# A change to a kernel

A Trainium2 kernel in Tile. Each change is traced through the code before it is run; then its result is given, and at the end why.

## The inputs

The reference program's inputs, by name, type and shape:

~~~text
x: float32 [32, 512, 512]
adj: int32 [512, 512]
L0_gnn_W: float32 [512, 256]
L0_gnn_a: float32 [2, 256, 1]
L1_gnn_Wq: float32 [512, 512]
L1_gnn_bq: float32 [512]
L1_gnn_Wk: float32 [512, 512]
L1_gnn_bk: float32 [512]
L1_gnn_Wv: float32 [512, 512]
L1_gnn_bv: float32 [512]
L1_gnn_Wo: float32 [512, 512]
L1_gnn_bo: float32 [512]
~~~

## The kernel

This version passes the check below.

~~~python
import math
from contextlib import ExitStack
import concourse.bass as bass
import concourse.tile as tile
from concourse import mybir
from concourse.masks import make_identity
from concourse._compat import with_exitstack
F32 = mybir.dt.float32
AF = mybir.ActivationFunctionType
ALU = mybir.AluOpType
P = 128
EPS = 1e-5
ALPHA = 0.2
NEG = -1000000000.0
MASKED = -1e30
MIN_INIT = 3e38
@with_exitstack
def kernel_body(
    ctx: ExitStack,
    tc: tile.TileContext,
    x: bass.AP,
    xt: bass.AP,
    adj: bass.AP,
    w: bass.AP,
    wt: bass.AP,
    a: bass.AP,
    wqt: bass.AP,
    wkt: bass.AP,
    wvt: bass.AP,
    wot: bass.AP,
    bq: bass.AP,
    bk: bass.AP,
    bv: bass.AP,
    bo: bass.AP,
    out: bass.AP,
):
    nc = tc.nc
    B, N, F = x.shape
    F1 = w.shape[1]
    H = 8
    D = F // H
    NB = N // P
    FC = F // P
    OC = F1 // P
    NP = H // 2
    SCALE = 1.0 / math.sqrt(D)
    assert math.frexp(SCALE)[0] == 0.5 and D == 64
    const = ctx.enter_context(tc.tile_pool(name="const", bufs=1))
    io = ctx.enter_context(tc.tile_pool(name="io", bufs=1))
    act = ctx.enter_context(tc.tile_pool(name="act", bufs=1))
    prob = ctx.enter_context(tc.tile_pool(name="prob", bufs=2))
    small = ctx.enter_context(tc.tile_pool(name="small", bufs=4))
    ps_s = ctx.enter_context(tc.tile_pool(name="ps_s", bufs=3, space=bass.MemoryType.PSUM))
    ps_t = ctx.enter_context(tc.tile_pool(name="ps_t", bufs=2, space=bass.MemoryType.PSUM))
    ps_m = ctx.enter_context(tc.tile_pool(name="ps_m", bufs=3, space=bass.MemoryType.PSUM))
    ident = const.tile([P, P], F32, name="ident")
    make_identity(nc, ident)
    eps = const.tile([P, 1], F32, name="eps")
    nc.gpsimd.memset(eps, EPS)
    w_sb = const.tile([P, FC, F1 + 1], F32, name="w_sb")
    wn_sb = const.tile([P, FC, P], F32, name="wn_sb")
    mask0 = const.tile([P, NB, N], F32, name="mask0")
    mask1 = const.tile([P, NB, N], F32, name="mask1")
    wq_sb = const.tile([P, FC, F], F32, name="wq_sb")
    wk_sb = const.tile([P, FC, F], F32, name="wk_sb")
    wv_sb = const.tile([P, FC, F], F32, name="wv_sb")
    wo_sb = const.tile([P, FC, F], F32, name="wo_sb")
    bq_sb = const.tile([P, FC], F32, name="bq_sb")
    bk_sb = const.tile([P, FC], F32, name="bk_sb")
    bv_sb = const.tile([P, F], F32, name="bv_sb")
    bo_sb = const.tile([P, F], F32, name="bo_sb")
    def load_x(b):
        xt_sb = io.tile([P, FC, N], F32, name=f"xt_{b}", tag="xt")
        nc.sync.dma_start(xt_sb, xt[b].rearrange("(c p) n -> p c n", p=P))
        x_sb = io.tile([P, NB, F], F32, name=f"x_{b}", tag="x")
        nc.sync.dma_start(x_sb, x[b].rearrange("(c p) f -> p c f", p=P))
        return xt_sb, x_sb
    nc.sync.dma_start(w_sb[:, :, :F1], w.rearrange("(c p) o -> p c o", p=P))
    loaded = {0: load_x(0)}
    wt_sb = prob.tile([P, OC, F], F32, name="wt_sb", tag="e", bufs=1)
    nc.scalar.dma_start(wt_sb, wt.rearrange("(c p) f -> p c f", p=P))
    a_sb = const.tile([P, OC, 2], F32, name="a_sb")
    nc.scalar.dma_start(a_sb, a)
    adj_sb = act.tile([P, NB, N], adj.dtype, name="adj_sb", tag="x1t")
    nc.scalar.dma_start(adj_sb, adj.rearrange("(c p) n -> p c n", p=P))
    for c in range(NB):
        nc.vector.tensor_scalar(
            mask0[:, c, :], adj_sb[:, c, :], -1.0, -NEG, ALU.add, ALU.mult
        )
        nc.vector.tensor_scalar(
            mask1[:, c, :], adj_sb[:, c, :], 0.0, MASKED, ALU.is_equal, ALU.mult
        )
    for dst, src in ((wq_sb, wqt), (wk_sb, wkt), (wv_sb, wvt), (wo_sb, wot)):
        nc.scalar.dma_start(dst, src.rearrange("(c p) d -> p c d", p=P))
    nc.gpsimd.dma_start(bq_sb, bq)
    nc.gpsimd.dma_start(bk_sb, bk)
    nc.gpsimd.dma_start(bv_sb, bv.partition_broadcast(P))
    nc.gpsimd.dma_start(bo_sb, bo.partition_broadcast(P))
    pa = ps_m.tile([P, FC, 2], F32, name="pa", tag="m")
    for c in range(FC):
        for o in range(OC):
            nc.tensor.matmul(
                pa[:, c, :],
                wt_sb[:, o, c * P : (c + 1) * P],
                a_sb[:, o, :],
                start=(o == 0),
                stop=(o == OC - 1),
            )
    nc.vector.tensor_copy(w_sb[:, :, F1 : F1 + 1], pa[:, :, 0:1])
    for c in range(FC):
        nc.vector.tensor_copy(wn_sb[:, c, :], pa[:, c, 1:2].to_broadcast([P, P]))
    def matmul_f(ps, lhs, rhs):
        for c in range(FC):
            nc.tensor.matmul(ps, lhs(c), rhs(c), start=(c == 0), stop=(c == FC - 1))
    def layernorm(z, name):
        stats = small.tile([P, NB, 6], F32, name=f"stats_{name}", tag="stats")
        mv = small.tile([P, NB, 2], F32, name=f"mv_{name}", tag="mv")
        for i in range(NB):
            nc.vector.bn_stats(stats[:, i, :], z[:, i, :])
            nc.vector.bn_aggr(mv[:, i, :], stats[:, i, :])
        rstd = small.tile([P, NB], F32, name=f"rstd_{name}", tag="rstd")
        nc.scalar.activation(rstd, mv[:, :, 1], AF.Sqrt, bias=eps)
        nc.vector.reciprocal(rstd, rstd)
        for i in range(NB):
            nc.vector.tensor_scalar(
                z[:, i, :],
                z[:, i, :],
                mv[:, i, 0:1],
                rstd[:, i : i + 1],
                ALU.subtract,
                ALU.mult,
            )
    def exp_rows(p, scores, mask, total, name):
        least = small.tile([P, 1], F32, name=f"least_{name}", tag="least")
        nc.vector.tensor_tensor_reduce(
            out=p,
            in0=scores,
            in1=mask,
            scale=-1.0,
            scalar=MIN_INIT,
            op0=ALU.add,
            op1=ALU.min,
            accum_out=least,
        )
        nc.scalar.activation(p, p, AF.Exp, bias=least, scale=-1.0, accum_out=total)
    def transpose_rows(dst, src, c, name, engine):
        pt = ps_t.tile([P, NB * P], F32, name=f"pt_{name}", tag="t")
        for i in range(NB):
            nc.tensor.transpose(
                pt[:, i * P : (i + 1) * P], src[:, i, c * P : (c + 1) * P], ident
            )
        if engine == "act":
            nc.scalar.copy(dst, pt)
        else:
            nc.vector.tensor_copy(dst, pt)
    st = {}
    def layer0_scores(b):
        xt_sb, x_sb = loaded[b]
        h_sb = act.tile([P, NB, F1 + 1], F32, name=f"h_{b}", tag="h")
        z = act.tile([P, NB, F], F32, name=f"x1_{b}", tag="x1")
        for i in range(NB):
            ph = ps_m.tile([P, F1 + 1], F32, name=f"ph_{b}_{i}", tag="m")
            matmul_f(
                ph, lambda c: xt_sb[:, c, i * P : (i + 1) * P], lambda c: w_sb[:, c, :]
            )
            nc.scalar.copy(h_sb[:, i, :], ph)
            nc.gpsimd.tensor_tensor(
                z[:, i, F1:], x_sb[:, i, F1:], h_sb[:, i, :F1], ALU.add
            )
        pn = ps_m.tile([P, N], F32, name=f"pn_{b}", tag="m")
        matmul_f(pn, lambda c: wn_sb[:, c, :], lambda c: xt_sb[:, c, :])
        e = prob.tile([P, NB, N], F32, name=f"e_{b}", tag="e", bufs=1)
        total = small.tile([P, NB], F32, name=f"tot0_{b}", tag="total", bufs=6)
        for i in range(NB):
            ei = e[:, i, :]
            nc.scalar.activation(ei, pn, AF.Identity, bias=h_sb[:, i, F1 : F1 + 1])
            nc.vector.scalar_tensor_tensor(ei, ei, ALPHA, ei, ALU.mult, ALU.max)
        for i in range(NB):
            exp_rows(e[:, i, :], e[:, i, :], mask0[:, i, :], total[:, i : i + 1], f"0_{b}_{i}")
        nc.vector.reciprocal(total, total)
        st["l0", b] = h_sb, z, e, total
    def layer0_values(b):
        x_sb = loaded.pop(b)[1]
        h_sb, z, e, total = st.pop(("l0", b))
        et = prob.tile([P, NB, N], F32, name=f"et_{b}", tag="pt")
        for j in range(NB):
            transpose_rows(et[:, j, :], e, j, f"e_{b}_{j}", "act" if j % 2 else "dve")
        for i in range(NB):
            po = ps_m.tile([P, F1], F32, name=f"po_{b}_{i}", tag="m")
            for j in range(NB):
                nc.tensor.matmul(
                    po,
                    et[:, j, i * P : (i + 1) * P],
                    h_sb[:, j, :F1],
                    start=(j == 0),
                    stop=(j == NB - 1),
                )
            nc.vector.scalar_tensor_tensor(
                z[:, i, :F1], po, total[:, i : i + 1], x_sb[:, i, :F1], ALU.mult, ALU.add
            )
        layernorm(z, f"0_{b}")
        if b + 1 < B:
            loaded[b + 1] = load_x(b + 1)
        res = act.tile([P, NB, F], F32, name=f"res_{b}", tag="res", bufs=2)
        for i in range(NB):
            nc.gpsimd.tensor_tensor(res[:, i, :], z[:, i, :], bo_sb, ALU.add)
        st["x1", b] = z
        st["res", b] = res
    def transpose_x1(b):
        z = st.pop(("x1", b))
        x1t = act.tile([P, FC, N], F32, name=f"x1t_{b}", tag="x1t")
        for c in range(FC):
            transpose_rows(x1t[:, c, :], z, c, f"x1_{b}_{c}", "act" if c % 2 else "dve")
        st["x1t", b] = x1t
    def project_qk(b, hp):
        x1t = st["x1t", b]
        cols = slice(hp * P, (hp + 1) * P)
        for what, w_t, bias in (("q", wq_sb, bq_sb), ("k", wk_sb, bk_sb)):
            ps = ps_m.tile([P, N], F32, name=f"p{what}_{b}_{hp}", tag="m")
            matmul_f(ps, lambda c: w_t[:, c, cols], lambda c: x1t[:, c, :])
            t = act.tile([P, N], F32, name=f"{what}_{b}_{hp}", tag=what, bufs=3)
            if what == "q":
                nc.vector.tensor_scalar(
                    t, ps, bias[:, hp : hp + 1], SCALE, ALU.add, ALU.mult
                )
            else:
                nc.scalar.activation(t, ps, AF.Identity, bias=bias[:, hp : hp + 1])
            st[what, b, hp] = t
    def project_v(b):
        x1t = st["x1t", b]
        v = act.tile([P, NB, F], F32, name=f"v_{b}", tag="v", bufs=2)
        for i in range(NB):
            ps = ps_m.tile([P, F], F32, name=f"pv_{b}_{i}", tag="m")
            matmul_f(
                ps, lambda c: x1t[:, c, i * P : (i + 1) * P], lambda c: wv_sb[:, c, :]
            )
            nc.vector.tensor_tensor(v[:, i, :], ps, bv_sb, ALU.add)
        st["v", b] = v
    def head_scores(b, hp):
        q, k = st.pop(("q", b, hp)), st.pop(("k", b, hp))
        heads = []
        for j in range(2):
            p = prob.tile([P, NB, N], F32, name=f"p_{b}_{hp}_{j}", tag="p", bufs=4)
            total = small.tile([P, NB], F32, name=f"tot_{b}_{hp}_{j}", tag="total", bufs=6)
            heads.append((p, total))
        for i in range(NB):
            for j, (p, total) in enumerate(heads):
                rows = slice(j * D, (j + 1) * D)
                ps = ps_s.tile([P, N], F32, name=f"ps_{b}_{hp}_{i}_{j}", tag="s")
                nc.tensor.matmul(
                    ps, q[rows, i * P : (i + 1) * P], k[rows, :], start=True, stop=True
                )
                exp_rows(
                    p[:, i, :], ps, mask1[:, i, :], total[:, i : i + 1], f"{b}_{hp}_{i}_{j}"
                )
        for p, total in heads:
            nc.vector.reciprocal(total, total)
            for i in range(NB):
                nc.vector.tensor_scalar(
                    p[:, i, :], p[:, i, :], total[:, i : i + 1], None, ALU.mult
                )
        st["p", b, hp] = [p for p, _ in heads]
    def head_values(b, hp):
        v = st["v", b]
        if hp == 0:
            st["ot", b] = act.tile([P, NP, N], F32, name=f"ot_{b}", tag="ot")
        pts = []
        for j, p in enumerate(st.pop(("p", b, hp))):
            pt = prob.tile([P, NB, N], F32, name=f"pt_{b}_{hp}_{j}", tag="pt")
            for c in range(NB):
                transpose_rows(
                    pt[:, c, :], p, c, f"p_{b}_{hp}_{j}_{c}", "act" if c % 2 else "dve"
                )
            pts.append(pt)
        po = ps_m.tile([P, N], F32, name=f"pav_{b}_{hp}", tag="m")
        for j, pt in enumerate(pts):
            head = 2 * hp + j
            for c in range(NB):
                nc.tensor.matmul(
                    po[j * D : (j + 1) * D, :],
                    v[:, c, head * D : (head + 1) * D],
                    pt[:, c, :],
                    start=(c == 0),
                    stop=(c == NB - 1),
                )
        nc.scalar.copy(st["ot", b][:, hp, :], po)
    def finish(b):
        ot, res = st.pop(("ot", b)), st.pop(("res", b))
        for i in range(NB):
            ps = ps_m.tile([P, F], F32, name=f"pf_{b}_{i}", tag="m")
            matmul_f(
                ps, lambda c: ot[:, c, i * P : (i + 1) * P], lambda c: wo_sb[:, c, :]
            )
            nc.vector.tensor_tensor(res[:, i, :], ps, res[:, i, :], ALU.add)
        layernorm(res, f"1_{b}")
        nc.sync.dma_start(out[b].rearrange("(c p) f -> p c f", p=P), res)
    layer0_scores(0)
    layer0_values(0)
    transpose_x1(0)
    project_v(0)
    project_qk(0, 0)
    before = None
    for b in range(B):
        more = b + 1 < B
        for hp in range(NP):
            head_scores(b, hp)
            if hp + 1 < NP:
                project_qk(b, hp + 1)
            if before is not None:
                head_values(*before)
            before = (b, hp)
            if hp == 0 and b > 0:
                finish(b - 1)
            if more:
                if hp == 0:
                    layer0_scores(b + 1)
                elif hp == 1:
                    layer0_values(b + 1)
                elif hp == 2:
                    transpose_x1(b + 1)
                else:
                    project_v(b + 1)
                    project_qk(b + 1, 0)
    head_values(*before)
    finish(B - 1)
def kernel(
    x,
    adj,
    L0_gnn_W,
    L0_gnn_a,
    L1_gnn_Wq,
    L1_gnn_bq,
    L1_gnn_Wk,
    L1_gnn_bk,
    L1_gnn_Wv,
    L1_gnn_bv,
    L1_gnn_Wo,
    L1_gnn_bo,
):
    import numpy as np
    import concourse.bacc as bacc
    from concourse.bass_utils import run_bass_kernel_spmd
    x, adj, W, a, Wq, bq, Wk, bk, Wv, bv, Wo, bo = (
        np.asarray(v)
        for v in (
            x, adj, L0_gnn_W, L0_gnn_a, L1_gnn_Wq, L1_gnn_bq, L1_gnn_Wk, L1_gnn_bk,
            L1_gnn_Wv, L1_gnn_bv, L1_gnn_Wo, L1_gnn_bo,
        )
    )
    laid_out = {
        "x": x,
        "xt": x.transpose(0, 2, 1),
        "adj": adj,
        "w": W,
        "wt": W.T,
        "a": a.reshape(2, -1, P).transpose(2, 1, 0),
        "wqt": Wq.T,
        "wkt": Wk.T,
        "wvt": Wv.T,
        "wot": Wo.T,
        "bq": bq.reshape(-1, P).T,
        "bk": bk.reshape(-1, P).T,
        "bv": bv,
        "bo": bo,
    }
    nc = bacc.Bacc("TRN2", target_bir_lowering=False, num_devices=1)
    arrays, args = {}, []
    for name, v in laid_out.items():
        v = np.ascontiguousarray(v)
        arrays[f"in_{name}_dram"] = v
        args.append(
            nc.dram_tensor(
                f"in_{name}_dram", v.shape, mybir.dt.from_np(v.dtype), kind="ExternalInput"
            ).ap()
        )
    args.append(nc.dram_tensor("out_0_dram", x.shape, F32, kind="ExternalOutput").ap())
    with tile.TileContext(nc) as tc:
        kernel_body(tc, *args)
    r = run_bass_kernel_spmd(nc, [arrays], core_ids=[0])
    return r.results[0]["out_0_dram"]
~~~

## The check

Each version is built for the chip and then run in the instruction-level simulator with its race detector on. The run must end, and the outputs must be finite and agree with the reference within bounds. A version can fail by a data race, a semaphore race, a deadlock, NaN or inf, wrong values, a read of memory that it has not written, or a refusal by the build. The simulator fills memory that was never written with NaN and refuses most reads of bytes that still belong to an earlier tile. Tile gives a tile its slot at its first write; tiles of one tag take their slots in the order in which the code first writes them, while other ready work may be reordered; a deadlock over slots is found when the kernel is built.

## Change 1, to the kernel above

~~~diff
--- before.py
+++ after.py
@@ -6,9 +6,11 @@
 from concourse.masks import make_identity
 from concourse._compat import with_exitstack
 F32 = mybir.dt.float32
+BF16 = mybir.dt.bfloat16
 AF = mybir.ActivationFunctionType
 ALU = mybir.AluOpType
 P = 128
+G = 32
 EPS = 1e-5
 ALPHA = 0.2
 NEG = -1000000000.0
@@ -50,38 +52,38 @@
     act = ctx.enter_context(tc.tile_pool(name="act", bufs=1))
     prob = ctx.enter_context(tc.tile_pool(name="prob", bufs=2))
     small = ctx.enter_context(tc.tile_pool(name="small", bufs=4))
-    ps_s = ctx.enter_context(tc.tile_pool(name="ps_s", bufs=3, space=bass.MemoryType.PSUM))
-    ps_t = ctx.enter_context(tc.tile_pool(name="ps_t", bufs=2, space=bass.MemoryType.PSUM))
-    ps_m = ctx.enter_context(tc.tile_pool(name="ps_m", bufs=3, space=bass.MemoryType.PSUM))
+    ps_s = ctx.enter_context(tc.tile_pool(name="ps_s", bufs=4, space=bass.MemoryType.PSUM))
+    ps_m = ctx.enter_context(tc.tile_pool(name="ps_m", bufs=4, space=bass.MemoryType.PSUM))
+    ctx.enter_context(tc.manual_schedule(engines={mybir.EngineType.PE}))
     ident = const.tile([P, P], F32, name="ident")
     make_identity(nc, ident)
     eps = const.tile([P, 1], F32, name="eps")
     nc.gpsimd.memset(eps, EPS)
-    w_sb = const.tile([P, FC, F1 + 1], F32, name="w_sb")
-    wn_sb = const.tile([P, FC, P], F32, name="wn_sb")
+    w_sb = const.tile([P, FC, F1 + 2], F32, name="w_sb")
     mask0 = const.tile([P, NB, N], F32, name="mask0")
-    mask1 = const.tile([P, NB, N], F32, name="mask1")
+    mask1 = const.tile([P, NB, N], BF16, name="mask1")
     wq_sb = const.tile([P, FC, F], F32, name="wq_sb")
     wk_sb = const.tile([P, FC, F], F32, name="wk_sb")
     wv_sb = const.tile([P, FC, F], F32, name="wv_sb")
     wo_sb = const.tile([P, FC, F], F32, name="wo_sb")
     bq_sb = const.tile([P, FC], F32, name="bq_sb")
+    bqs_sb = const.tile([P, FC], F32, name="bqs_sb")
     bk_sb = const.tile([P, FC], F32, name="bk_sb")
-    bv_sb = const.tile([P, F], F32, name="bv_sb")
+    bv_sb = const.tile([P, FC], F32, name="bv_sb")
     bo_sb = const.tile([P, F], F32, name="bo_sb")
     def load_x(b):
         xt_sb = io.tile([P, FC, N], F32, name=f"xt_{b}", tag="xt")
         nc.sync.dma_start(xt_sb, xt[b].rearrange("(c p) n -> p c n", p=P))
-        x_sb = io.tile([P, NB, F], F32, name=f"x_{b}", tag="x")
+        x_sb = io.tile([P, NB, F], F32, name=f"x_{b}", tag="x", bufs=3)
         nc.sync.dma_start(x_sb, x[b].rearrange("(c p) f -> p c f", p=P))
         return xt_sb, x_sb
     nc.sync.dma_start(w_sb[:, :, :F1], w.rearrange("(c p) o -> p c o", p=P))
     loaded = {0: load_x(0)}
-    wt_sb = prob.tile([P, OC, F], F32, name="wt_sb", tag="e", bufs=1)
+    wt_sb = prob.tile([P, OC, F], F32, name="wt_sb", tag="t", bufs=3)
     nc.scalar.dma_start(wt_sb, wt.rearrange("(c p) f -> p c f", p=P))
     a_sb = const.tile([P, OC, 2], F32, name="a_sb")
     nc.scalar.dma_start(a_sb, a)
-    adj_sb = act.tile([P, NB, N], adj.dtype, name="adj_sb", tag="x1t")
+    adj_sb = prob.tile([P, NB, N], adj.dtype, name="adj_sb", tag="t", bufs=3)
     nc.scalar.dma_start(adj_sb, adj.rearrange("(c p) n -> p c n", p=P))
     for c in range(NB):
         nc.vector.tensor_scalar(
@@ -90,12 +92,14 @@
         nc.vector.tensor_scalar(
             mask1[:, c, :], adj_sb[:, c, :], 0.0, MASKED, ALU.is_equal, ALU.mult
         )
-    for dst, src in ((wq_sb, wqt), (wk_sb, wkt), (wv_sb, wvt), (wo_sb, wot)):
+    for dst, src in ((wv_sb, wvt), (wq_sb, wqt), (wk_sb, wkt), (wo_sb, wot)):
         nc.scalar.dma_start(dst, src.rearrange("(c p) d -> p c d", p=P))
     nc.gpsimd.dma_start(bq_sb, bq)
     nc.gpsimd.dma_start(bk_sb, bk)
-    nc.gpsimd.dma_start(bv_sb, bv.partition_broadcast(P))
+    with nc.allow_non_contiguous_dma(reason="512 numbers, once"):
+        nc.gpsimd.dma_start(bv_sb, bv.rearrange("(c p) -> p c", p=P))
     nc.gpsimd.dma_start(bo_sb, bo.partition_broadcast(P))
+    nc.vector.tensor_scalar(bqs_sb, bq_sb, SCALE, None, ALU.mult)
     pa = ps_m.tile([P, FC, 2], F32, name="pa", tag="m")
     for c in range(FC):
         for o in range(OC):
@@ -106,12 +110,12 @@
                 start=(o == 0),
                 stop=(o == OC - 1),
             )
-    nc.vector.tensor_copy(w_sb[:, :, F1 : F1 + 1], pa[:, :, 0:1])
-    for c in range(FC):
-        nc.vector.tensor_copy(wn_sb[:, c, :], pa[:, c, 1:2].to_broadcast([P, P]))
+    nc.vector.tensor_copy(w_sb[:, :, F1 : F1 + 2], pa)
     def matmul_f(ps, lhs, rhs):
         for c in range(FC):
             nc.tensor.matmul(ps, lhs(c), rhs(c), start=(c == 0), stop=(c == FC - 1))
+    def psum(name):
+        return ps_m.tile([P, N], F32, name=name, tag="m")
     def layernorm(z, name):
         stats = small.tile([P, NB, 6], F32, name=f"stats_{name}", tag="stats")
         mv = small.tile([P, NB, 2], F32, name=f"mv_{name}", tag="mv")
@@ -131,7 +135,7 @@
                 ALU.mult,
             )
     def exp_rows(p, scores, mask, total, name):
-        least = small.tile([P, 1], F32, name=f"least_{name}", tag="least")
+        least = small.tile([P, 1], F32, name=f"least_{name}", tag="least", bufs=8)
         nc.vector.tensor_tensor_reduce(
             out=p,
             in0=scores,
@@ -143,186 +147,247 @@
             accum_out=least,
         )
         nc.scalar.activation(p, p, AF.Exp, bias=least, scale=-1.0, accum_out=total)
-    def transpose_rows(dst, src, c, name, engine):
-        pt = ps_t.tile([P, NB * P], F32, name=f"pt_{name}", tag="t")
-        for i in range(NB):
+    def blocks_tile(name):
+        return prob.tile([P, 4, FC, NB, G], F32, name=name, tag="t", bufs=3)
+    def transpose_blocks(t, i, src):
+        nc.vector.transpose(
+            t[:, :, :, i, :].rearrange("p r c q -> p c r q"),
+            src.rearrange("p (c r k) -> p c r k", r=4, k=G),
+        )
+    def move_blocks(dst, t, ordered):
+        for g in range(4):
+            for r in range(4):
+                part, src = slice(r * G, (r + 1) * G), t[g * G : (g + 1) * G, r]
+                if ordered:
+                    nc.sync.dma_start(
+                        dst[part].rearrange("p c (i g q) -> p (c i) g q", g=4, q=G)[:, :, g],
+                        src.rearrange("p c i q -> p (c i) q"),
+                    )
+                else:
+                    nc.sync.dma_start(
+                        dst[part, :, g * P : (g + 1) * P],
+                        src.rearrange("p c i q -> p c (i q)"),
+                    )
+    def turned(pool, name, **kw):
+        return pool.tile([P, FC, N], F32, name=name, **kw)
+    st = {}
+    def l0_project(b, i):
+        xt_sb, x_sb = loaded[b]
+        if i == 0:
+            st["h", b] = act.tile([P, NB, F1 + 2], F32, name=f"h_{b}", tag="h")
+            st["x1", b] = x_sb
+        h_sb, z = st["h", b], x_sb
+        ph = ps_m.tile([P, F1 + 2], F32, name=f"ph_{b}_{i}", tag="m")
+        matmul_f(ph, lambda c: xt_sb[:, c, i * P : (i + 1) * P], lambda c: w_sb[:, c, :])
+        nc.scalar.copy(h_sb[:, i, :], ph)
+        nc.gpsimd.tensor_tensor(z[:, i, F1:], z[:, i, F1:], h_sb[:, i, :F1], ALU.add)
+    def l0_scores(b):
+        h_sb = st["h", b]
+        pn = psum(f"pn_{b}")
+        for j in range(NB):
             nc.tensor.transpose(
-                pt[:, i * P : (i + 1) * P], src[:, i, c * P : (c + 1) * P], ident
-            )
-        if engine == "act":
-            nc.scalar.copy(dst, pt)
-        else:
-            nc.vector.tensor_copy(dst, pt)
-    st = {}
-    def layer0_scores(b):
-        xt_sb, x_sb = loaded[b]
-        h_sb = act.tile([P, NB, F1 + 1], F32, name=f"h_{b}", tag="h")
-        z = act.tile([P, NB, F], F32, name=f"x1_{b}", tag="x1")
-        for i in range(NB):
-            ph = ps_m.tile([P, F1 + 1], F32, name=f"ph_{b}_{i}", tag="m")
-            matmul_f(
-                ph, lambda c: xt_sb[:, c, i * P : (i + 1) * P], lambda c: w_sb[:, c, :]
-            )
-            nc.scalar.copy(h_sb[:, i, :], ph)
-            nc.gpsimd.tensor_tensor(
-                z[:, i, F1:], x_sb[:, i, F1:], h_sb[:, i, :F1], ALU.add
-            )
-        pn = ps_m.tile([P, N], F32, name=f"pn_{b}", tag="m")
-        matmul_f(pn, lambda c: wn_sb[:, c, :], lambda c: xt_sb[:, c, :])
-        e = prob.tile([P, NB, N], F32, name=f"e_{b}", tag="e", bufs=1)
-        total = small.tile([P, NB], F32, name=f"tot0_{b}", tag="total", bufs=6)
-        for i in range(NB):
-            ei = e[:, i, :]
-            nc.scalar.activation(ei, pn, AF.Identity, bias=h_sb[:, i, F1 : F1 + 1])
-            nc.vector.scalar_tensor_tensor(ei, ei, ALPHA, ei, ALU.mult, ALU.max)
-        for i in range(NB):
-            exp_rows(e[:, i, :], e[:, i, :], mask0[:, i, :], total[:, i : i + 1], f"0_{b}_{i}")
+                pn[:, j * P : (j + 1) * P],
+                h_sb[:, j, F1 + 1 : F1 + 2].to_broadcast([P, P]),
+                ident,
+            )
+        total = small.tile([P, NB], F32, name=f"tot0_{b}", tag="total0", bufs=2)
+        t = blocks_tile(f"et_b_{b}")
+        for i0 in range(0, NB, 2):
+            e = prob.tile([P, 2, N], F32, name=f"e_{b}_{i0}", tag="p", bufs=5)
+            for i in range(i0, i0 + 2):
+                ei = e[:, i - i0, :]
+                nc.scalar.activation(
+                    ei, pn, AF.Identity, bias=h_sb[:, i, F1 : F1 + 1]
+                )
+                nc.vector.scalar_tensor_tensor(ei, ei, ALPHA, ei, ALU.mult, ALU.max)
+                exp_rows(ei, ei, mask0[:, i, :], total[:, i : i + 1], f"0_{b}_{i}")
+                transpose_blocks(t, i, ei)
         nc.vector.reciprocal(total, total)
-        st["l0", b] = h_sb, z, e, total
-    def layer0_values(b):
-        x_sb = loaded.pop(b)[1]
-        h_sb, z, e, total = st.pop(("l0", b))
-        et = prob.tile([P, NB, N], F32, name=f"et_{b}", tag="pt")
+        et = turned(prob, f"et_{b}", tag="pt", bufs=4)
+        move_blocks(et, t, True)
+        st["l0", b] = et, total
+    def l0_values(b, i):
+        h_sb, z = st["h", b], st["x1", b]
+        et, total = st["l0", b]
+        po = ps_m.tile([P, F1], F32, name=f"po_{b}_{i}", tag="m")
         for j in range(NB):
-            transpose_rows(et[:, j, :], e, j, f"e_{b}_{j}", "act" if j % 2 else "dve")
-        for i in range(NB):
-            po = ps_m.tile([P, F1], F32, name=f"po_{b}_{i}", tag="m")
-            for j in range(NB):
-                nc.tensor.matmul(
-                    po,
-                    et[:, j, i * P : (i + 1) * P],
-                    h_sb[:, j, :F1],
-                    start=(j == 0),
-                    stop=(j == NB - 1),
-                )
-            nc.vector.scalar_tensor_tensor(
-                z[:, i, :F1], po, total[:, i : i + 1], x_sb[:, i, :F1], ALU.mult, ALU.add
-            )
+            nc.tensor.matmul(
+                po, et[:, j, i * P : (i + 1) * P], h_sb[:, j, :F1], start=(j == 0), stop=(j == NB - 1)
+            )
+        nc.vector.scalar_tensor_tensor(
+            z[:, i, :F1], po, total[:, i : i + 1], z[:, i, :F1], ALU.mult, ALU.add
+        )
+        if i == NB - 1:
+            l0_end(b)
+    def l0_end(b):
+        z = st["x1", b]
+        loaded.pop(b)
         layernorm(z, f"0_{b}")
         if b + 1 < B:
             loaded[b + 1] = load_x(b + 1)
-        res = act.tile([P, NB, F], F32, name=f"res_{b}", tag="res", bufs=2)
+        t = blocks_tile(f"x1t_b_{b}")
         for i in range(NB):
-            nc.gpsimd.tensor_tensor(res[:, i, :], z[:, i, :], bo_sb, ALU.add)
-        st["x1", b] = z
-        st["res", b] = res
-    def transpose_x1(b):
-        z = st.pop(("x1", b))
-        x1t = act.tile([P, FC, N], F32, name=f"x1t_{b}", tag="x1t")
-        for c in range(FC):
-            transpose_rows(x1t[:, c, :], z, c, f"x1_{b}_{c}", "act" if c % 2 else "dve")
+            transpose_blocks(t, i, z[:, i, :])
+        x1t = turned(act, f"x1t_{b}", tag="x1t")
+        move_blocks(x1t, t, True)
         st["x1t", b] = x1t
-    def project_qk(b, hp):
+        for i in range(NB):
+            nc.gpsimd.tensor_tensor(z[:, i, :], z[:, i, :], bo_sb, ALU.add)
+    def project(b, hp, what):
         x1t = st["x1t", b]
         cols = slice(hp * P, (hp + 1) * P)
-        for what, w_t, bias in (("q", wq_sb, bq_sb), ("k", wk_sb, bk_sb)):
-            ps = ps_m.tile([P, N], F32, name=f"p{what}_{b}_{hp}", tag="m")
-            matmul_f(ps, lambda c: w_t[:, c, cols], lambda c: x1t[:, c, :])
-            t = act.tile([P, N], F32, name=f"{what}_{b}_{hp}", tag=what, bufs=3)
-            if what == "q":
-                nc.vector.tensor_scalar(
-                    t, ps, bias[:, hp : hp + 1], SCALE, ALU.add, ALU.mult
-                )
-            else:
-                nc.scalar.activation(t, ps, AF.Identity, bias=bias[:, hp : hp + 1])
-            st[what, b, hp] = t
-    def project_v(b):
+        w_t = wq_sb if what == "q" else wk_sb
+        ps = psum(f"p{what}_{b}_{hp}")
+        matmul_f(ps, lambda c: w_t[:, c, cols], lambda c: x1t[:, c, :])
+        t = act.tile([P, N], F32, name=f"{what}_{b}_{hp}", tag=what, bufs=2)
+        if what == "q":
+            nc.scalar.activation(
+                t, ps, AF.Identity, bias=bqs_sb[:, hp : hp + 1], scale=SCALE
+            )
+        else:
+            nc.scalar.activation(t, ps, AF.Identity, bias=bk_sb[:, hp : hp + 1])
+        st[what, b, hp] = t
+    def project_v(b, i):
         x1t = st["x1t", b]
-        v = act.tile([P, NB, F], F32, name=f"v_{b}", tag="v", bufs=2)
-        for i in range(NB):
-            ps = ps_m.tile([P, F], F32, name=f"pv_{b}_{i}", tag="m")
-            matmul_f(
-                ps, lambda c: x1t[:, c, i * P : (i + 1) * P], lambda c: wv_sb[:, c, :]
-            )
-            nc.vector.tensor_tensor(v[:, i, :], ps, bv_sb, ALU.add)
-        st["v", b] = v
-    def head_scores(b, hp):
-        q, k = st.pop(("q", b, hp)), st.pop(("k", b, hp))
-        heads = []
+        v = act.tile([P, F], F32, name=f"v_{b}_{i}", tag="v", bufs=7)
+        ps = psum(f"pv_{b}_{i}")
+        matmul_f(ps, lambda c: x1t[:, c, i * P : (i + 1) * P], lambda c: wv_sb[:, c, :])
+        nc.scalar.copy(v, ps)
+        st["v", b, i] = v
+    def head_scores(b, hp, i):
+        q, k = st["q", b, hp], st["k", b, hp]
+        if i == 0:
+            st["t", b, hp] = [blocks_tile(f"t_{b}_{hp}_{j}") for j in range(2)]
+            st["tot", b, hp] = small.tile(
+                [P, NB, 2], F32, name=f"tot_{b}_{hp}", tag="total", bufs=3
+            )
+        if i % 2 == 0:
+            st["pp"] = [
+                prob.tile([P, 2, N], F32, name=f"p_{b}_{hp}_{i}_{j}", tag="p", bufs=5)
+                for j in range(2)
+            ]
+        total = st["tot", b, hp]
+        pss = []
         for j in range(2):
-            p = prob.tile([P, NB, N], F32, name=f"p_{b}_{hp}_{j}", tag="p", bufs=4)
-            total = small.tile([P, NB], F32, name=f"tot_{b}_{hp}_{j}", tag="total", bufs=6)
-            heads.append((p, total))
-        for i in range(NB):
-            for j, (p, total) in enumerate(heads):
-                rows = slice(j * D, (j + 1) * D)
-                ps = ps_s.tile([P, N], F32, name=f"ps_{b}_{hp}_{i}_{j}", tag="s")
-                nc.tensor.matmul(
-                    ps, q[rows, i * P : (i + 1) * P], k[rows, :], start=True, stop=True
-                )
-                exp_rows(
-                    p[:, i, :], ps, mask1[:, i, :], total[:, i : i + 1], f"{b}_{hp}_{i}_{j}"
-                )
-        for p, total in heads:
+            rows = slice(j * D, (j + 1) * D)
+            ps = ps_s.tile([P, N], F32, name=f"ps_{b}_{hp}_{i}_{j}", tag="s")
+            nc.tensor.matmul(
+                ps, q[rows, i * P : (i + 1) * P], k[rows, :], start=True, stop=True
+            )
+            pss.append(ps)
+        for j in range(2):
+            exp_rows(
+                st["pp"][j][:, i % 2, :],
+                pss[j],
+                mask1[:, i, :],
+                total[:, i, j : j + 1],
+                f"{b}_{hp}_{i}_{j}",
+            )
+        for j in range(2):
+            transpose_blocks(st["t", b, hp][j], i, st["pp"][j][:, i % 2, :])
+        if i == NB - 1:
             nc.vector.reciprocal(total, total)
-            for i in range(NB):
-                nc.vector.tensor_scalar(
-                    p[:, i, :], p[:, i, :], total[:, i : i + 1], None, ALU.mult
-                )
-        st["p", b, hp] = [p for p, _ in heads]
+            wide = small.tile([P, NB, 2, D], F32, name=f"wide_{b}_{hp}", tag="wide", bufs=2)
+            nc.gpsimd.tensor_copy(wide, total.unsqueeze(3).to_broadcast([P, NB, 2, D]))
+            st["wide", b, hp] = wide
+            st["pt", b, hp] = []
+            for j, t in enumerate(st.pop(("t", b, hp))):
+                pt = turned(prob, f"pt_{b}_{hp}_{j}", tag="pt", bufs=4)
+                move_blocks(pt, t, False)
+                st["pt", b, hp].append(pt)
     def head_values(b, hp):
-        v = st["v", b]
-        if hp == 0:
-            st["ot", b] = act.tile([P, NP, N], F32, name=f"ot_{b}", tag="ot")
-        pts = []
-        for j, p in enumerate(st.pop(("p", b, hp))):
-            pt = prob.tile([P, NB, N], F32, name=f"pt_{b}_{hp}_{j}", tag="pt")
-            for c in range(NB):
-                transpose_rows(
-                    pt[:, c, :], p, c, f"p_{b}_{hp}_{j}_{c}", "act" if c % 2 else "dve"
-                )
-            pts.append(pt)
-        po = ps_m.tile([P, N], F32, name=f"pav_{b}_{hp}", tag="m")
-        for j, pt in enumerate(pts):
-            head = 2 * hp + j
-            for c in range(NB):
+        pts, wide = st.pop(("pt", b, hp)), st.pop(("wide", b, hp))
+        po = psum(f"pav_{b}_{hp}")
+        for c in range(NB):
+            for j in range(2):
+                head = 2 * hp + j
                 nc.tensor.matmul(
                     po[j * D : (j + 1) * D, :],
-                    v[:, c, head * D : (head + 1) * D],
-                    pt[:, c, :],
+                    st["v", b, c][:, head * D : (head + 1) * D],
+                    pts[j][:, c, :],
                     start=(c == 0),
                     stop=(c == NB - 1),
                 )
-        nc.scalar.copy(st["ot", b][:, hp, :], po)
-    def finish(b):
-        ot, res = st.pop(("ot", b)), st.pop(("res", b))
+        pr = psum(f"pr_{b}_{hp}")
         for i in range(NB):
-            ps = ps_m.tile([P, F], F32, name=f"pf_{b}_{i}", tag="m")
-            matmul_f(
-                ps, lambda c: ot[:, c, i * P : (i + 1) * P], lambda c: wo_sb[:, c, :]
-            )
-            nc.vector.tensor_tensor(res[:, i, :], ps, res[:, i, :], ALU.add)
-        layernorm(res, f"1_{b}")
-        nc.sync.dma_start(out[b].rearrange("(c p) f -> p c f", p=P), res)
-    layer0_scores(0)
-    layer0_values(0)
-    transpose_x1(0)
-    project_v(0)
-    project_qk(0, 0)
+            nc.tensor.transpose(
+                pr[:, i * P : (i + 1) * P],
+                wide[:, i, :, :].rearrange("p j d -> p (j d)"),
+                ident,
+            )
+        ot = act.tile([P, N], F32, name=f"ot_{b}_{hp}", tag="ot", bufs=5)
+        nc.scalar.copy(
+            ot.rearrange("p (i g q) -> p i g q", i=NB, g=4),
+            po.rearrange("p (g i q) -> p i g q", g=4, i=NB),
+        )
+        nc.vector.tensor_tensor(ot, ot, pr, ALU.mult)
+        st["ot", b, hp] = ot
+    def finish(b, i):
+        z = st["x1", b]
+        ps = psum(f"pf_{b}_{i}")
+        matmul_f(
+            ps, lambda c: st["ot", b, c][:, i * P : (i + 1) * P], lambda c: wo_sb[:, c, :]
+        )
+        nc.vector.tensor_tensor(z[:, i, :], ps, z[:, i, :], ALU.add)
+        if i == NB - 1:
+            layernorm(z, f"1_{b}")
+            nc.sync.dma_start(out[b].rearrange("(c p) f -> p c f", p=P), z)
+    pb = psum("pb")
+    matmul_f(pb, lambda c: bv_sb[:, c : c + 1].to_broadcast([P, P]), lambda c: wo_sb[:, c, :])
+    nc.vector.tensor_tensor(bo_sb, pb, bo_sb, ALU.add)
+    for i in range(NB):
+        l0_project(0, i)
+    l0_scores(0)
+    for i in range(NB):
+        l0_values(0, i)
+    project(0, 0, "q")
+    project(0, 0, "k")
+    for i in range(NB - 1):
+        project_v(0, i)
     before = None
     for b in range(B):
         more = b + 1 < B
+        def qk(bb, hp):
+            project(bb, hp, "q")
+            project(bb, hp, "k")
         for hp in range(NP):
-            head_scores(b, hp)
-            if hp + 1 < NP:
-                project_qk(b, hp + 1)
+            head_scores(b, hp, 0)
+            head_scores(b, hp, 1)
+            if hp == 0:
+                project_v(b, NB - 1)
+                qk(b, 1)
+            elif hp == 1:
+                if b > 0:
+                    for i in range(NB - 1):
+                        finish(b - 1, i)
+            elif hp == 2:
+                if more:
+                    for i in range(NB):
+                        l0_values(b + 1, i)
+            elif more:
+                qk(b + 1, 0)
+            head_scores(b, hp, 2)
+            head_scores(b, hp, 3)
             if before is not None:
                 head_values(*before)
             before = (b, hp)
-            if hp == 0 and b > 0:
-                finish(b - 1)
-            if more:
-                if hp == 0:
-                    layer0_scores(b + 1)
-                elif hp == 1:
-                    layer0_values(b + 1)
-                elif hp == 2:
-                    transpose_x1(b + 1)
-                else:
-                    project_v(b + 1)
-                    project_qk(b + 1, 0)
+            if hp == 0:
+                if more:
+                    for i in range(NB):
+                        l0_project(b + 1, i)
+                    l0_scores(b + 1)
+            elif hp == 1:
+                qk(b, 2)
+            elif hp == 2:
+                if b > 0:
+                    finish(b - 1, NB - 1)
+                qk(b, 3)
+            elif more:
+                for i in range(NB - 1):
+                    project_v(b + 1, i)
     head_values(*before)
-    finish(B - 1)
+    for i in range(NB):
+        finish(B - 1, i)
 def kernel(
     x,
     adj,
~~~

### Trace

1. Hunks in order.
- Constants `BF16`, `G = 32`.
- `ps_t` removed; `ps_s` 4 and `ps_m` 4 banks; `manual_schedule` on PE; `w_sb` F1+2 wide; `mask1` bf16; `bqs_sb` new; `bv_sb` [P, FC]; tag "x" bufs 3; `wt_sb`, `adj_sb` on tag "t" (3).
- Weight order, `bv` load, `bqs_sb`.
- `pa` copied whole; `psum()`.
- `least` bufs 8.
- DVE block transposes plus SBUF DMAs; layer 0 in place in `x_sb`; new tags p, pt, v, ot, wide; late normalisation; `bv` folded into `bo_sb`; new schedule.

2. Shapes. D=64, H=8 give F=512, FC=4, NP=4. `z[:, i, F1:]` added to `h[:, :F1]` gives F1=256. `head_scores` runs i=0..3 and "c r k" splits N by FC, so N=512, NB=4. PSUM: 4+4 = 8 banks; `ph` is 258 fp32, `pa` 8, all within a bank.

3. SBUF per partition, bytes.
- const: ident 512, eps 32, w_sb 4128, mask0 8192, mask1 4096, four weights 32768, four biases 128, bo 2048, a_sb 32: 51936.
- io: xt 8192, x 24576: 32768.
- act: h 4128, x1t 8192, q and k 8192, v 14336, ot 10240: 45088.
- prob: t 24576, p 20480, pt 32768: 77824.
- small: stats 384, mv 128, rstd 128, least 256, total0 64, total 96, wide 4096: 5152.
Sum 212768. The Trainium skill, "SBUF — State Buffer", gives 224 KiB less 16 KiB scratch, about 208 KiB. The margin is very small, with 32-byte padding; a further reserve could overflow it, and none is printed.

4. Block layout. `transpose_blocks` gives t[32g+a, r, c, i, q] = src_i[32g+q, 128c+32r+a], the DVE swapping 32×32 blocks. `move_blocks` ordered writes dst[32r+a, c, 128i+32g+q], the true transpose. Unordered puts that element at column 128g+32i+q. `po` then has columns (g i q), and the `scalar.copy` reorders them to (i g q). All 16 (g, r) DMAs cover dst fully; every i of t is written before `move_blocks`. Partitions come from dim 0 on both sides. The `t` view has three free dims, which fits a 4-D operand.

5. Arithmetic. `pn[p, 128j+n]` = h[n, j, F1+1], the neighbour score, written by `scalar.copy` over F1+2 columns, whose weights come from `pa`. `pr[(j d), 128i+n]` = 1/total[n, i, j], matching `ot` rows and columns. q = SCALE·ps + SCALE·bq. Softmax rows sum to one, so `pb` = bv·Woᵀ on every partition, added once to `bo_sb` before any `l0_end` reads it. -1e30 fits bf16's range. In `l0_end` the transposes read z before the `bo_sb` add, tracked on one tile. The stationary operands with a step-0 broadcast (`h_sb`, `bv_sb`): the Trainium skill does not say whether the builder takes them; an open risk.

6. `po` groups interleave now: c outer, j inner, `start=(c == 0)` for both. j=0 writes partitions 0-63, j=1 64-127. The Trainium skill, "PSUM — Partial Sum Buffer", states that a start clears only the quadrants written, so the groups are independent. The two score matmuls use different row tiles but separate `ps_s` tiles.

7. PE order. `manual_schedule` reads as PE running in written order; its body is not printed. Each slot must then be freed without a later PE instruction. Notation HS, HV, F for head_scores, head_values, finish.

8. Tags q, k (2). q00, q01, then q02 is written after HS(0,1,3): q00 was last read at HS(0,0,3). q03 follows HS(0,2,3), q10 comes mid hp=3 with q02 done, q11 mid hp=0 with q03 done. Free each time.

9. Tag v (7). v00..v03 hold 4; v10..v12 make 7 at the end of hp=3. v13 is written in b=1, hp=0, after HS(1,0,1). Its slot needs a v0x freed, and each v0c is last read by HV(0,3): `st["v", b, c]`. HV(0,3) stands after HS(1,0,3), later than `project_v(1, 3)` in PE order. Is that a cycle? The matmuls of pv_1_3 only need a PSUM slot; the waiting write is `nc.scalar.copy(v, ps)` on ScalarE. PE goes on to qk(1,1), HS(1,0,2..3), HV(0,3). The question is whether these need that copy.

10. ScalarE is not in the manual set, so ready work (the q11, k11 activations, the Exps) can pass the waiting copy. Tag "m": pv_1_3 stays held; pq, pk take two slots and drain through q and k slots freed in step 8. HV(0,3) takes `po` and `pr`, two of the remaining three. Earlier m tiles: pv_1_0..2 drained into free v slots. HS(1,0,2..3) needs `ps_s`, p and t slots. HV(0,3) needs pt_0_3, wide_0_3, and its matmuls free v00 after c=0. The copy then proceeds. No cycle, provided only PE is fixed.

11. Tag pt (4). Order: et_0, pt00×2, et_1, pt01×2, pt02×2, ... At the end of HS(0,1,3): pt00×2, et_1, pt01_0 are 4; pt01_1 waits for HV(0,0), next on PE and needing only pt00. Freed. et_1 is read by `l0_values(1)` mid hp=2, before pt02. et_2 comes after HV(0,3) with pt10×2 live: 3. Queued DMAs that wait do not feed the HV that frees them.

12. Tag t (3). wt, adj, et_b_0, then x1t_b_0 after wt frees at `pa`. hp=2: t02×2 are first written at HS(0,2,0), needing t01_0 or et_b freed (both moved without PE help); x1t_b_1 is the third. t01_1 waits on HV(0,0), done earlier. Its move into x1t (1 slot) needs x1t_0 freed, last read by qk(0,3) at the end of hp=2, after HS(0,2,2..3) and HV(0,1). Those need t02, already slotted, and pt01, already moved. HS(0,3,0) needs two t slots: t02_0 and t02_1 move into pt slots freed by et_1 and HV(0,0). Closed.

13. Tag x (3), xt (1). x_3 loads in `l0_end(2)`, b=1, hp=2, and needs x_0, freed by F(0,3) and its store at the end of that hp; x_3 is first read in b=2, hp=0. xt frees at `l0_project`. h_1 waits for `l0_values(0)`, earlier.

14. Tag ot (5). ot00..03, ot10 make 5 at b=1, hp=1. ot11 comes from HV(1,1), whose copy waits for ot00, last read by F(0,3), the next PE work, needing ot0x and one m slot: `po`, `pr` hold two, so a slot remains. Wide (2): wide02 waits for HV(0,0), earlier. Total (3) and p (5) free through DVE and GpSimd. Last trip: HV(B-1,3) precedes all four finishes.

15. Weighing. Layouts and sums check out; bufs of 7, 5 and 4 each close with one waiting write that PE does not depend on. The possible faults, in order met: a build refusal for SBUF with so few bytes spare or for the broadcast stationary operands, then a slot deadlock if a blocked write holds its queue. The riskiest access is v13's `nc.scalar.copy(v, ps)`, closed by `engines={mybir.EngineType.PE}` leaving ScalarE free. A pass is the likelier outcome, narrowly.

Verdict before the run: it passes the check (chance of passing: 55 in 100).

### Result

The version passed the check.

## Why change 1 passed

A near version deadlocked:

~~~text
DeadlockException: Deadlock detected!
Tile x_3_1395 (needed by I-1396, InstDMACopy from kernel.py::78) is waiting for a slot of tag 'x' of pool 'io' (bufs=1); all of that tag's slots are held by x_2_709.
Tile x1_2_1106 (needed by I-1113, InstTensorTensor from kernel.py::183) is waiting for a slot of tag 'x1' of pool 'act' (bufs=2); all of that tag's slots are held by x1_0_142, x1_1_438.
Tile pav_1_1_1486 (needed by I-1487, InstMatmult from kernel.py::304) is waiting for a slot of tag 'm' of pool 'ps_m' (bufs=4); all of that tag's slots are held by po_2_0_1352, po_2_1_1358, po_2_2_1364, po_2_3_1370.
[cut]
~~~

From that version to this one:

~~~diff
--- before.py
+++ after.py
@@ -75,5 +75,5 @@
         xt_sb = io.tile([P, FC, N], F32, name=f"xt_{b}", tag="xt")
         nc.sync.dma_start(xt_sb, xt[b].rearrange("(c p) n -> p c n", p=P))
-        x_sb = io.tile([P, NB, F], F32, name=f"x_{b}", tag="x")
+        x_sb = io.tile([P, NB, F], F32, name=f"x_{b}", tag="x", bufs=3)
         nc.sync.dma_start(x_sb, x[b].rearrange("(c p) f -> p c f", p=P))
         return xt_sb, x_sb
@@ -176,10 +176,10 @@
         if i == 0:
             st["h", b] = act.tile([P, NB, F1 + 2], F32, name=f"h_{b}", tag="h")
-            st["x1", b] = act.tile([P, NB, F], F32, name=f"x1_{b}", tag="x1", bufs=2)
-        h_sb, z = st["h", b], st["x1", b]
+            st["x1", b] = x_sb
+        h_sb, z = st["h", b], x_sb
         ph = ps_m.tile([P, F1 + 2], F32, name=f"ph_{b}_{i}", tag="m")
         matmul_f(ph, lambda c: xt_sb[:, c, i * P : (i + 1) * P], lambda c: w_sb[:, c, :])
         nc.scalar.copy(h_sb[:, i, :], ph)
-        nc.gpsimd.tensor_tensor(z[:, i, F1:], x_sb[:, i, F1:], h_sb[:, i, :F1], ALU.add)
+        nc.gpsimd.tensor_tensor(z[:, i, F1:], z[:, i, F1:], h_sb[:, i, :F1], ALU.add)
     def l0_scores(b):
         h_sb = st["h", b]
@@ -198,6 +198,7 @@
                 ei = e[:, i - i0, :]
                 nc.scalar.activation(
-                    ei, pn, AF.Prelu, bias=h_sb[:, i, F1 : F1 + 1], alpha=ALPHA
+                    ei, pn, AF.Identity, bias=h_sb[:, i, F1 : F1 + 1]
                 )
+                nc.vector.scalar_tensor_tensor(ei, ei, ALPHA, ei, ALU.mult, ALU.max)
                 exp_rows(ei, ei, mask0[:, i, :], total[:, i : i + 1], f"0_{b}_{i}")
                 transpose_blocks(t, i, ei)
@@ -207,5 +208,4 @@
         st["l0", b] = et, total
     def l0_values(b, i):
-        x_sb = loaded[b][1]
         h_sb, z = st["h", b], st["x1", b]
         et, total = st["l0", b]
@@ -216,5 +216,5 @@
             )
         nc.vector.scalar_tensor_tensor(
-            z[:, i, :F1], po, total[:, i : i + 1], x_sb[:, i, :F1], ALU.mult, ALU.add
+            z[:, i, :F1], po, total[:, i : i + 1], z[:, i, :F1], ALU.mult, ALU.add
         )
         if i == NB - 1:
~~~

PE runs in written order under `manual_schedule(engines={mybir.EngineType.PE})`, so a slot that a PE instruction waits on must free without a later PE instruction. The tightest place is the layer-0 tile `z`. Batch 0's `z` is held until `finish(b - 1, NB - 1)` at the end of b=1, hp=2. Earlier in that same hp, `l0_values(b + 1, i)` already writes batch 2's `z`. Three batches are live at once.

The near version gave `z` its own tag, `tag="x1", bufs=2`, so `x1_2` waited on `x1_0` and `x1_1`. The evacuation `scalar_tensor_tensor(z[:, i, :F1], po, ...)` had nowhere to write, and `po_2_0` to `po_2_3` kept all four "m" slots. `pav_1_1` got none, and it stands ahead of the `finish` that frees `x1_0`. `x_3` waited on `x_2`, whose readers were stuck behind `x1_2`. The message names these waits; the PE order that closes the cycle comes from the code.

Here `st["x1", b] = x_sb` with `tag="x", bufs=3` holds `x_0`, `x_1` and `x_2` in the same 24576 bytes. `x_2` is slotted at its load in b=0, hp=2, so each `po_2_i` drains. `x_3` waits for `x_0`'s store, but it is first read at b=2, hp=0. The near version produced no program; this version was not run on a chip.

The trace in hindsight. Two steps are misworded, neither touching the verdict. Step 1 calls p, pt, v and ot new tags; they existed before, and only their shapes or `bufs` changed. Step 7 says each slot must free without a later PE instruction; that holds only for a slot on which a PE instruction ahead of the freeing one waits, itself or through other waits, since v13, ot11 and `x_3` each wait for later PE work and the version passes. Step 13 decided it: three "x" slots, with `x_3` waiting on a finish that precedes its first read. It did not test whether `po_2_0` to `po_2_3` could fill "m", which is what stopped the near version. Step 15 ranked the `v` copy as riskiest instead of `z`.

Steps 7 and 10 rested on the unprinted body of `manual_schedule`. The pass settles, for the build and the simulator, three doubts: the 212768 bytes (recounted) fit, the step-0 broadcast operands are accepted, and a write waiting for a slot closed no cycle on ScalarE or the sync queue. It settles nothing about the chip.

To carry over. When PE order is fixed and the finish of one batch is moved later, count how many batches of each long-lived tile are live at every PSUM evacuation that writes it. Check that tiles waiting on that slot cannot fill the PSUM tag ahead of the matmul that frees it.
